# GRU prologue: bias loading and spreading rebuilt around one small DMA and a selector matmul, with the related start-up waits and query scaling moved between engines

A Trainium2 kernel in raw Bass, reviewed for correctness before it was run.

## The reference

~~~python
import numpy as np
import jax
import jax.numpy as jnp
def _softmax(x, axis=-1):
    return jax.nn.softmax(x, axis=axis)
def _gelu(x):
    return jax.nn.gelu(x, approximate=True)
def _silu(x):
    return jax.nn.silu(x)
def _sigmoid(x):
    return jax.nn.sigmoid(x)
def _layernorm(x, axis=-1, eps=1e-05):
    m = jnp.mean(x, axis=axis, keepdims=True)
    v = jnp.var(x, axis=axis, keepdims=True)
    return (x - m) / jnp.sqrt(v + eps)
def _scatter_add(tgt, idx, src, axis=0):
    return tgt.at[idx].add(src)
def _segment_sum(src, seg, n):
    return jax.ops.segment_sum(src, seg, n)
kernel_name = 'mk_cond_resid_d2_seqx_r4_4a3a72'
def setup_inputs(seed: int=0):
    np.random.seed(seed)
    _w = jnp.asarray
    def _rec_inputs():
        import jax
        import jax.numpy as jnp
        _rk = jax.random.key(seed)
        x = -1.394e-06 + 0.9999 * jax.random.normal(jax.random.fold_in(_rk, 1), (32, 64, 512), jnp.float32)
        _lenS = 64 - jax.random.randint(jax.random.fold_in(_rk, 7), (32,), 0, max(1, 64 // 4) + 1, jnp.int32)
        _lenS2 = 64 - jax.random.randint(jax.random.fold_in(_rk, 8), (32,), 0, max(1, 64 // 4) + 1, jnp.int32)
        cond_2048 = -0.00499425 + 1.0058 * jax.random.normal(jax.random.fold_in(_rk, 11), (32, 512), jnp.float32)
        return (x, cond_2048)
    x, cond_2048 = _rec_inputs()
    def _L0_cond_setup():
        import jax, jax.numpy as jnp
        import numpy as np
        B, T, D = (16, 128, 512)
        key = jax.random.key(seed)
        k0, k1, k2, k3 = jax.random.split(key, 4)
        scale = 1.0 / np.sqrt(D)
        return {'initial_state': jax.random.normal(k0, (B, D), jnp.float32), 'inputs': jax.random.normal(k1, (B, T, D), jnp.float32), 'W_ih': jax.random.normal(k2, (D, 3 * D), jnp.float32) * scale, 'W_hh': jax.random.normal(k3, (D, 3 * D), jnp.float32) * scale, 'b_ih': jnp.zeros((3 * D,), jnp.float32), 'b_hh': jnp.zeros((3 * D,), jnp.float32)}
    _L0_cond_all = _L0_cond_setup()
    _L0_cond_in = {k: v for k, v in _L0_cond_all.items() if k in ('W_ih', 'W_hh', 'b_ih', 'b_hh')}
    del _L0_cond_all
    def _L1_cond_setup():
        import jax, jax.numpy as jnp
        import numpy as np
        NUM_BLOCKS = 8
        NUM_LAYERS = 4
        EPS = 1e-06
        key = jax.random.key(seed)
        ks = jax.random.split(key, 6)
        B, S, H = (4, 1024, 512)
        inputs = jax.random.normal(ks[0], (B, S, H), dtype=jnp.float32)
        query_vectors = jax.random.normal(ks[1], (NUM_LAYERS, H), dtype=jnp.float32) * 0.01
        lim = float(np.sqrt(6.0 / (H + H)))
        Wk = jax.random.uniform(ks[2], (H, H), minval=-lim, maxval=lim, dtype=jnp.float32)
        Wo = jax.random.uniform(ks[3], (H, H), minval=-lim, maxval=lim, dtype=jnp.float32)
        rms_weight = jnp.ones((H,), dtype=jnp.float32)
        ln_gamma = jnp.ones((H,), dtype=jnp.float32)
        ln_beta = jnp.zeros((H,), dtype=jnp.float32)
        return {'inputs': inputs, 'layer_idx': 1, 'rms_weight': rms_weight, 'query_vectors': query_vectors, 'Wk': Wk, 'Wo': Wo, 'ln_gamma': ln_gamma, 'ln_beta': ln_beta}
    _L1_cond_all = _L1_cond_setup()
    _L1_cond_in = {k: v for k, v in _L1_cond_all.items() if k in ('rms_weight', 'Wk', 'Wo', 'ln_gamma', 'ln_beta')}
    del _L1_cond_all
    return {'x': x, 'cond_2048': cond_2048, 'L0_cond_W_ih': _L0_cond_in['W_ih'], 'L0_cond_W_hh': _L0_cond_in['W_hh'], 'L0_cond_b_ih': _L0_cond_in['b_ih'], 'L0_cond_b_hh': _L0_cond_in['b_hh'], 'L1_cond_rms_weight': _L1_cond_in['rms_weight'], 'L1_cond_Wk': _L1_cond_in['Wk'], 'L1_cond_Wo': _L1_cond_in['Wo'], 'L1_cond_ln_gamma': _L1_cond_in['ln_gamma'], 'L1_cond_ln_beta': _L1_cond_in['ln_beta']}
def reference(x, cond_2048, L0_cond_W_ih, L0_cond_W_hh, L0_cond_b_ih, L0_cond_b_hh, L1_cond_rms_weight, L1_cond_Wk, L1_cond_Wo, L1_cond_ln_gamma, L1_cond_ln_beta):
    import jax
    import jax.numpy as jnp
    def _L0_cond_ref(initial_state, inputs, W_ih, W_hh, b_ih, b_hh):
        import jax, jax.numpy as jnp
        import numpy as np
        B, T, D = (16, 128, 512)
        def cell(h, x):
            gi = x @ W_ih + b_ih
            gh = h @ W_hh + b_hh
            i_r, i_z, i_n = jnp.split(gi, 3, axis=-1)
            h_r, h_z, h_n = jnp.split(gh, 3, axis=-1)
            r = jax.nn.sigmoid(i_r + h_r)
            z = jax.nn.sigmoid(i_z + h_z)
            n = jnp.tanh(i_n + r * h_n)
            h_new = (1.0 - z) * n + z * h
            return (h_new, h_new)
        xs = jnp.swapaxes(inputs, 0, 1)
        _, hs = jax.lax.scan(cell, initial_state, xs)
        return jnp.swapaxes(hs, 0, 1)
    def _L1_cond_ref(inputs, layer_idx, rms_weight, query_vectors, Wk, Wo, ln_gamma, ln_beta):
        import jax, jax.numpy as jnp
        import numpy as np
        NUM_BLOCKS = 8
        NUM_LAYERS = 4
        EPS = 1e-06
        B, S, H = inputs.shape
        block_size = max(1, S // NUM_BLOCKS)
        n_blocks = S // block_size
        block_repr = inputs.reshape(B, n_blocks, block_size, H).sum(axis=2)
        keys = jnp.einsum('bnh,kh->bnk', block_repr, Wk)
        rms = jnp.sqrt(jnp.mean(keys * keys, axis=-1, keepdims=True) + EPS)
        keys = keys / rms * rms_weight
        q = query_vectors[layer_idx]
        scores = jnp.einsum('bnh,h->bn', keys, q)
        attn = jax.nn.softmax(scores, axis=-1)
        attended = jnp.einsum('bn,bnh->bh', attn, block_repr)
        attended = jnp.broadcast_to(attended[:, None, :], (B, S, H))
        proj = jnp.einsum('bsh,kh->bsk', attended, Wo)
        x = inputs + proj
        mu = jnp.mean(x, axis=-1, keepdims=True)
        var = jnp.mean((x - mu) ** 2, axis=-1, keepdims=True)
        out = (x - mu) / jnp.sqrt(var + EPS) * ln_gamma + ln_beta
        return out
    x = x + _L0_cond_ref(cond_2048, x, L0_cond_W_ih, L0_cond_W_hh, L0_cond_b_ih, L0_cond_b_hh)
    x = x + _L1_cond_ref(x, 1, L1_cond_rms_weight, cond_2048, L1_cond_Wk, L1_cond_Wo, L1_cond_ln_gamma, L1_cond_ln_beta)
    return x
_drawn_inputs = setup_inputs
def setup_inputs(seed=0):
    import zlib
    import numpy as np
    out = dict(_drawn_inputs(seed))
    spreads = {'L0_cond_b_ih': (0.0, 0.1),
     'L0_cond_b_hh': (0.0, 0.1),
     'L1_cond_rms_weight': (1.0, 0.2),
     'L1_cond_ln_gamma': (1.0, 0.2),
     'L1_cond_ln_beta': (0.0, 0.1)}
    factors = {}
    for name, (base, spread) in spreads.items():
        noise = np.random.default_rng([zlib.crc32(name.encode()), seed]).standard_normal(out[name].shape)
        drawn = base * np.exp(spread * noise) if base else spread * noise
        out[name] = jnp.asarray(drawn.astype(out[name].dtype))
    for name, factor in factors.items():
        out[name] = (out[name] * factor).astype(out[name].dtype)
    return out
~~~

## The kernel before

This version passed the check below.

Parts that the change does not touch are left out, as marked.

~~~python
from contextlib import ExitStack
import concourse.bass as bass
from concourse import mybir
F32 = mybir.dt.float32
F32R = mybir.dt.float32r
ALU = mybir.AluOpType
ACT = mybir.ActivationFunctionType
AX = mybir.AxisListType
B, T, D = 32, 64, 512
P = 128
NJ = D // P
G3 = 3 * P
Q = P // B
NQ = T // Q
S = 8
NB = T // S
NI = NQ // Q
EPS = 1e-6
def gru_block_attention(nc, x_tok_d, x_t_d, cond_d, w_ih_d, w_hh_d, b_ih_d, b_hh_rz_d, bias_d, recs_d, rows_d, wk_t_d,
                        wo_t_d, out):
    ctx = ExitStack()
    with ctx:
        def sb(name, shape, dt=F32):
            return ctx.enter_context(nc.sbuf_tensor(name, shape, dt))
        def pb(name):
            return ctx.enter_context(nc.psum_tensor(name, [P, 512], F32))
        def sem(name):
            return ctx.enter_context(nc.semaphore(name))
# ... lines 29 to 32 left out
        wo_t = sb("wo_t", [P, NJ, D])
        b_in = sb("b_in", [P, 3 * D])
        x1t = sb("x1t", [P, NQ, NJ, P])
        gcx = sb("gcx", [P, NQ, D])
        xt_hi = sb("xt_hi", [P, NJ, P], F32R)
        xt_lo = sb("xt_lo", [P, NJ, P], F32R)
        gi_tok = sb("gi_tok", [P, 2, G3])
        gi = sb("gi", [P, 2, Q * G3])
        hist = sb("hist", [P, S, P])
        turned = sb("turned", [P, S, P])
# ... lines 43 to 77 left out
        last_key, last_weight, first_weight = small[:, 0:2], small[:, 2:3], small[:, 3:4]
        last_var, last_rms, neg_max, odds_trash, weight_sum, denom = (small[:, c:c + 4] if c == 17 else small[:, c:c + 1] for c in (6, 7, 8, 17, 10, 11))
        cp_sums, cp_const, inv, inv_d = small[:, 12:14], small[:, 14:15], small[:, 15:16], small[:, 16:17]
        att_first, att_t, cp, cp_t, cp_sq, cp_beta = (end[:, c * P:(c + 1) * P] for c in range(6))
        gcp_own, gcp_all, cross_own, rstd_of, stats_trash = (end[:, c * P:(c + 4) * P] for c in range(6, 26, 4))
        cross, var, rstd, rstd_tok, s2c = (end[:, 26 * P + c * NQ:26 * P + (c + 1) * NQ] for c in range(5))
        keys_wq, b_of_tok, att_early, last_part = b_in[:, 0:D], b_in[:, D:D + P], b_in[:, D + P:D + 2 * P], b_in[:, D + 2 * P:D + 3 * P]
        gmask = b_in[:, 2 * D:3 * D].rearrange("p (j u) -> p j u", j=NJ)
        w_stage = gcx[:, 0:12, :].rearrange("p q n -> p (q n)").rearrange("p (k n) -> p k n", k=NJ)
        bias_in_rec = gcx[:, 12:14, :].rearrange("p q n -> p (q n)")[:, 0:6 * P]
        bias_rec = bias_in_rec[:, 0:D]
        zeros, rms_tok = gcx[:, 14, 0:P], gcx[:, 15, :]
        b_hh_rz = gi[:, 0, 0:2 * D].rearrange("p (j n) -> p j n", j=NJ)
        gates_ps, keys_ps = pb("gates_ps"), pb("keys_ps")
        gi_ps = [pb("gi_ps0"), pb("gi_ps1")]
        small_ps, third_ps, fourth_ps = pb("small_ps"), pb("third_ps"), pb("fourth_ps")
        first_ps = [pb("first_ps"), keys_ps, third_ps, fourth_ps]
        out_ps = [first_ps[0], third_ps, small_ps, gi_ps[1], gates_ps, gi_ps[0]]
        cross_ps = [keys_ps, gi_ps[0], keys_ps]
        parts_i = [(0,), (1,), (2, 3)]
        w_ih_in = [sem(f"w_ih_in{k}") for k in range(NJ)]
        w_hh_in = [sem(f"w_hh_in{k}") for k in range(NJ)]
        bias_in, consts_in, wk_in, wo_in, h0_in, b_in_loaded, x_first_in = (
            sem("bias_in"), sem("consts_in"), sem("wk_in"), sem("wo_in"), sem("h0_in"), sem("b_in_loaded"),
            sem("x_first_in"))
        x_t_in, x_tok_in, h_tok_in = sem("x_t_in"), sem("x_tok_in"), sem("h_tok_in")
        gi_moved = [sem("gi_moved0"), sem("gi_moved1")]
        zeros_made, made = sem("zeros_made"), sem("made")
        warmed, pe_warmed, bias_summed, first_laid, first_seeded = (
            sem("warmed"), sem("pe_warmed"), sem("bias_summed"), sem("first_laid"), sem("first_seeded"))
        wq_ready, beta_turned, gmask_made, step_made = (
            sem("wq_ready"), sem("beta_turned"), sem("gmask_made"), sem("step_made"))
        w_hi_ready, w_lo_ready, b_in_ready = sem("w_hi_ready"), sem("w_lo_ready"), sem("b_in_ready")
        x_hi_ready, x_lo_ready = sem("x_hi_ready"), sem("x_lo_ready")
        gi_done, gi_tok_ready = sem("gi_done"), sem("gi_tok_ready")
        gates_ready, ht_ready, seeded = sem("gates_ready"), sem("ht_ready"), sem("seeded")
        n_pre_ready = [sem("n_pre_ready0"), sem("n_pre_ready1")]
        rz_ready, n_ready, rh_ready = sem("rz_ready"), sem("n_ready"), sem("rh_ready")
        terms_ready, h_ready = sem("terms_ready"), sem("h_ready")
# ... lines 117 to 149 left out
        def chunk(w, k, j):
            return w[:, k, :].rearrange("p (g j u) -> p j g u", g=3, j=NJ)[:, j]
        def gi_cols(j):
            return slice(j * G3, (j + 1) * G3)
        def gates_bank(t):
# ... lines 155 to 172 left out
        def _(sp):
            def move_gi(i, s):
# ... lines 175 to 178 left out
                if j == 0 and not (isinstance(q, int) and q < 3):
                    wait(sp, x1t_ready, q - 1)
                sp.dma_start(gi[j * B:(j + 1) * B, slot, :], gi_tok[:, tok, :]).then_inc(gi_moved[tok], 16)
            def load_x_t(quad):
                wait(sp, x_hi_ready, quad - 1)
                sp.dma_start(x1t_of(quad), x_t_d[:, bass.ds(quad * NJ, NJ), :]).then_inc(x_t_in, 16)
            def load_x_tok(quad):
                wait(sp, x1_ready, quad)
                sp.dma_start(gcx_of(quad), x_tok_d[:, bass.ds(quad, 1), :]).then_inc(x_tok_in, 16)
            def move_h(quad, slot, j):
                if j == 0:
# ... lines 190 to 193 left out
            def steps(i, first=False, last=False):
                if last:
                    sp.wait_ge(wq_ready, 2)
                for s in range(S):
                    if first and s == 3:
                        sp.dma_start(wo_t[:], wo_t_d.rearrange("(k p) n -> p k n", p=P)).then_inc(wo_in, 16)
                    if first and s == 7:
                        sp.dma_start(wk_t[:], wk_t_d.rearrange("(k p) n -> p k n", p=P)).then_inc(wk_in, 16)
                    if s % Q == 0 and not last:
                        load_x_t(i * 2 + s // Q + 2)
# ... lines 204 to 208 left out
                        for j in range(NJ):
                            move_h(i * 2 + s // Q, s // Q, j)
            def load_w_ih(k):
                sp.dma_start(w_stage[:, k, :], w_ih_d[k * P:(k + 1) * P, :]).then_inc(w_ih_in[k], 16)
            def load_w_hh(k):
                sp.dma_start(w_hh[:, k, :], w_hh_d[k * P:(k + 1) * P, :]).then_inc(w_hh_in[k], 16)
            sp.dma_start(x1t[:, 0], x_t_d[:, 0:NJ, :]).then_inc(x_first_in, 16)
            load_w_ih(0)
            load_w_ih(1)
            for j in range(NJ):
                sp.dma_start(bias_in_rec[j * B:(j + 1) * B, :], bias_d[j:j + 1, :].broadcast_to([B, 6 * P])
                             ).then_inc(bias_in, 16)
            load_w_ih(2)
            load_x_t(1)
            load_w_ih(3)
            sp.dma_start(hist[:, S - 1, :], cond_d).then_inc(h0_in, 16)
            sp.wait_ge(w_ih_in[0], 16)
            load_w_hh(0)
            sp.wait_ge(w_ih_in[1], 16)
            load_w_hh(1)
            sp.wait_ge(w_ih_in[2], 16)
            load_w_hh(2)
            sp.wait_ge(w_ih_in[3], 16)
            load_w_hh(3)
            sp.wait_ge(w_hh_in[2], 16)
            sp.dma_start(b_in[:], b_ih_d.rearrange("j n -> (j n)")[None, :].broadcast_to([P, 3 * D])
                         ).then_inc(b_in_loaded, 16)
            sp.dma_start(b_hh_rz.rearrange("p j n -> p (j n)"), b_hh_rz_d[None, :].broadcast_to([P, 2 * D])
                         ).then_inc(b_in_loaded, 16)
            for j in range(NJ):
                sp.dma_start(recs[j * B:(j + 1) * B].rearrange("p c u -> p (c u)"),
                             recs_d[j:j + 1, :].broadcast_to([B, 4 * P])).then_inc(consts_in, 16)
            sp.dma_start(tok_consts[:].rearrange("p c n -> p (c n)"), rows_d[None, 0:2 * D].broadcast_to([P, 2 * D])
                         ).then_inc(consts_in, 16)
            sp.dma_start(rms_tok, rows_d[None, 2 * D:].broadcast_to([P, D])).then_inc(consts_in, 16)
            move_gi(0, -1)
            sp.wait_ge(w_lo_ready, NJ)
            sp.wait_ge(gates_ready, 1)
            steps(0, first=True)
            with sp.Fori(1, NB - 1) as i:
                steps(i)
            steps(NB - 1, last=True)
            for j in range(NJ):
                if j == 0:
                    sp.wait_ge(h_ready, 3 * T - 2)
                    sp.wait_ge(x1_ready, NQ - 1)
                sp.dma_start(h_tok[:, j * P:(j + 1) * P], hist[j * B:(j + 1) * B, Q:S, :]).then_inc(h_tok_in, 16)
            for quad in range(NQ):
                sp.wait_ge(out_ready, quad + 1)
                sp.dma_start(out[:, quad, :], gcx[:, quad, :]).then_inc(out_stored, 16)
            sp.wait_ge(out_stored, 16 * NQ)
        @block.gpsimd
        def _(pool):
            pool.memset(ident[:], 0.0).then_inc(made, 1)
            pool.memset(same_b[:], 0.0).then_inc(made, 1)
            pool.memset(tok_of_b[:], 0.0).then_inc(made, 1)
            pool.memset(own_n[:], 0.0).then_inc(made, 1)
            pool.memset(half[:], -0.5).then_inc(made, 1)
            pool.memset(key_ss[:], 0.0).then_inc(made, 1)
            pool.memset(key_dot[:], 0.0).then_inc(made, 1)
            pool.memset(sums_of, 1.0).then_inc(made, 1)
            pool.wait_ge(made, 8)
            pool.affine_select(out=ident[:], in_=ident[:], compare_op=ALU.not_equal, fill=1.0, base=0,
                               pattern=[[-1, P]], channel_multiplier=1).then_inc(made, 1)
            for g in range(NJ):
                rows = slice(g * B, (g + 1) * B)
                v = same_b[rows, :].rearrange("p (j b) -> p j b", j=NJ)
                w = tok_of_b[rows, :].rearrange("p (b t) -> p b t", t=Q)
                pool.wait_ge(made, 9 + 3 * g)
                pool.affine_select(out=v, in_=v, compare_op=ALU.not_equal, fill=1.0, base=0,
                                   pattern=[[0, NJ], [-1, B]], channel_multiplier=1).then_inc(made, 1)
                pool.wait_ge(made, 10 + 3 * g)
                pool.affine_select(out=w, in_=w, compare_op=ALU.not_equal, fill=1.0, base=0,
                                   pattern=[[-1, B], [0, Q]], channel_multiplier=1).then_inc(made, 1)
                pool.wait_ge(made, 11 + 3 * g)
                pool.memset(own_n[rows, g:g + 1], 1.0).then_inc(made, 1)
            def save_block(nb):
                wait(pool, br_ready, nb + 1)
                pool.tensor_copy(br_all[:, bass.ds(nb * P, P)], br_cur[:])
                pool.tensor_copy(br_t[:, :, bass.ds(nb * B, B)],
                                 br_turned[:].rearrange("p (k b) -> p k b", k=NJ)).then_inc(br_saved, 1)
            pool.wait_ge(made, 9 + 3 * NJ)
            pool.wait_ge(b_in_loaded, 32)
            for j in range(NJ):
                rz_cols = b_in[:, j * G3 + P:(j + 1) * G3]
                pool.tensor_tensor(rz_cols, rz_cols, b_hh_rz[:, j, :], ALU.add).then_inc(b_in_ready, 1)
            pool.wait_ge(b_in_ready, NJ)
            pool.wait_ge(consts_in, 16 * (NJ + 2))
            pool.tensor_tensor(wq, wq, rms_tok, ALU.mult).then_inc(wq_ready, 1)
            pool.tensor_tensor(wq_rec, wq_rec, rms_rec, ALU.mult).then_inc(wq_ready, 1)
            with pool.Fori(1, NB) as i:
                save_block(i - 1)
            pool.wait_ge(gi_tok_ready, T - Q)
            pool.tensor_tensor(gmask, gamma_rec[:, None, :].broadcast_to([P, NJ, P]),
                               own_n[:, :, None].broadcast_to([P, NJ, P]), ALU.mult).then_inc(gmask_made, 1)
            for group in range(2):
                pool.wait_ge(key_var_ready, group + 1)
                pool.tensor_tensor(key_rms[:, group:group + 1], key_ss[:, group:group + 1], half[:, 0:1], ALU.pow
                                   ).then_inc(key_rms_ready, 1)
            pool.wait_ge(last_var_ready, 1)
            pool.tensor_tensor(last_rms, last_var, half[:, 0:1], ALU.pow).then_inc(last_rms_ready, 1)
        @block.scalar
        def _(act):
            def split_x(quad):
                wait(act, x_t_in, quad * 16)
                wait(act, gi_done, (quad - 1) * Q)
                act.activation(xt_hi[:], x1t_of(quad), ACT.Copy).then_inc(x_hi_ready, 1)
            act.wait_ge(zeros_made, 1)
            act.activation(scalar_warm[:], zeros[:, 0:1], ACT.Sigmoid).then_inc(warmed, 1)
            for k in range(NJ):
                if k == NJ - 1:
                    act.wait_ge(pe_warmed, Q + 1)
                    split_x(1)
                act.wait_ge(w_ih_in[k], 16)
                act.activation(w_ih_hi[:, k, :], w_stage[:, k, :], ACT.Copy).then_inc(w_hi_ready, 1)
            act.wait_ge(first_seeded, Q)
            act.activation(bhh_n[:], bias_rec[:, 3 * P:], ACT.Copy)
            def seed_n():
                act.activation(gates_ps[:, 3 * P:], bhh_n[:], ACT.Copy).then_inc(seeded, 1)
            def seed_rz(i, s, t):
                if s % Q == 0:
                    for tok in range(2):
                        wait(act, gi_moved[tok], (i * 2 + s // Q) * 32)
                first = (s % Q) * G3
                act.activation(gates_ps[:, P:3 * P], gi[:, (s // Q) % 2, first + P:first + G3], ACT.Copy
                               ).then_inc(seeded, 1)
            def square_keys(group):
# ... lines 336 to 339 left out
            def token_stats(quad, trash=third_ps[:]):
                wait(act, x1_ready, quad + 1)
                act.activation(trash, gcx_of(quad), ACT.Copy, scale=-1.0 / D, accum_out=column(x_mean, quad)
                               ).then_inc(mean_ready, 1)
                wait(act, mean_ready, quad + 1)
                act.activation(trash, gcx_of(quad), ACT.Square, bias=column(x_mean, quad),
                               accum_out=column(s2_tok, quad)).then_inc(s2_ready, 1)
            def add_beta(quad):
# ... lines 348 to 352 left out
                for k in range(NJ):
                    ins = act.activation(tile[:, k, :], tile[:, k, :], ACT.Identity,
                                         bias=beta_t[:, k * B:k * B + 1])
                ins.then_inc(beta_added, 1)
            def sum_wo(first):
                act.wait_ge(wo_in, 16)
                for k in (first, first + 1):
                    ins = act.activation(wo_t[:, k, :], wo_t[:, k, :], ACT.Copy, accum_out=wo_sum[:, k:k + 1])
                ins.then_inc(wo_summed, 1)
            def centre_wo(first):
                if first == 0:
                    act.wait_ge(wo_summed, 2)
                    act.activation(wo_sum[:], wo_sum[:], ACT.Copy, scale=-1.0 / D).then_inc(wo_summed, 1)
                act.wait_ge(wo_summed, 3)
                for k in (first, first + 1):
                    ins = act.activation(wo_t[:, k, :], wo_t[:, k, :], ACT.Identity, bias=wo_sum[:, k:k + 1])
                ins.then_inc(wo_centred, 1)
            def move_s2(first, quads, bank, col):
                for g in range(NJ):
                    rows = slice(g * B, (g + 1) * B)
                    v = bank[rows, col:col + quads * Q].rearrange("p (i g t) -> p i g t", g=Q, t=Q)[:, :, g, :]
                    ins = act.activation(s2[rows, first:first + quads].rearrange("p (i t) -> p i t", t=Q), v,
                                         ACT.Copy, scale=1.0 / D)
                ins.then_inc(s2_moved, 1)
            def step(i, s, peeled=False, last=False):
                t = i * S + s
# ... lines 379 to 386 left out
                seeds = not (isinstance(t, int) and t < Q - 1)
                if seeds:
                    wait(act, rh_ready, t + 1)
                    seed_n()
                for number, c in enumerate((slice(0, B), slice(B, P))):
                    wait(act, n_pre_ready[number], t + 1)
                    act.activation(n[:, c], n[:, c], ACT.Tanh).then_inc(n_ready, 1)
                if seeds:
                    seed_rz(i, s + 1, t + 1)
                if s % Q == 2 and not last:
                    split_x(i * 2 + s // Q + 2)
                quad = i * 2 + s // Q - 1
                if peeled and s == S - 1:
                    act.wait_ge(beta_turned, 1)
                if last and s == 4:
                    square_keys(0)
                if last and s == 6:
                    square_keys(1)
                    act.wait_ge(key_sq_ready, 2)
                if s % Q == 2 and not (peeled and s < Q):
                    token_stats(quad)
                if s % Q == 3 and not (peeled and s < Q):
                    add_beta(quad)
                if last and s < 2:
# ... lines 411 to 413 left out
                if last and s == 4:
                    act.wait_ge(mask_laid, 1)
                    act.activation(b_of_tok, small_ps[:, 0:P], ACT.Copy).then_inc(mask_ready, 1)
                if last and s == 5:
                    add_beta(NQ - 2)
# ... lines 419 to 433 left out
            act.activation(odds[:, 0:1], early_neg_max[:], ACT.Sigmoid, bias=neg_max, scale=-1.0)
            act.activation(odds[:, 1:4], fourth_ps[:, 4:7], ACT.Sigmoid, bias=neg_max).then_inc(odds_ready, 1)
            act.wait_ge(last_dot_ready, 1)
            act.activation(cp_sq, keys_ps[:, 0:P], ACT.Square, accum_out=last_key[:, 0:1]).then_inc(last_sq_ready, 1)
# ... lines 438 to 441 left out
            act.wait_ge(last_proj_ready, 1)
            act.activation(cp, gates_ps[:, 0:P], ACT.Copy, scale=last_weight).then_inc(cp_step, 1)
            act.activation(scalar_warm[:], half[:, 0:1], ACT.Sqrt, scale=-1.0).then_inc(warmed, 1)
            act.wait_ge(cp_ready, 1)
            act.wait_ge(last_sq_ready, 1)
# ... lines 447 to 454 left out
            def keep_rstd(part):
                owns = parts_i[part]
                act.wait_ge(rstd_laid, part + 1)
                act.activation(rstd_tok[:, owns[0] * Q:(owns[-1] + 1) * Q],
                               fourth_ps[:, P + owns[0] * Q:P + (owns[-1] + 1) * Q], ACT.Copy).then_inc(rstd_kept, 1)
            root(0)
            act.wait_ge(gcp_laid, 1)
            act.activation(gcp_all, gates_ps[:], ACT.Copy, scale=inv).then_inc(gcp_kept, 1)
            keep_rstd(0)
            root(1)
# ... lines 465 to 470 left out
        def _(pe):
# ... lines 472 to 486 left out
            def keys(group, part):
                if part == 0:
                    pe.wait_ge(gi_tok_ready, T - 1 - Q + group)
                    pe.wait_ge(wk_in, 16)
                    pe.wait_ge(br_saved, (4, NB - 1)[group])
                rows = slice(0, (4 - group) * B)
# ... lines 493 to 497 left out
            def step(i, s, first=False, last=False):
# ... lines 499 to 502 left out
                for k in range(NJ):
# ... lines 504 to 507 left out
                    for j in range(NJ):
                        mm = pe.matmul(gates_bank(t)[j * B:(j + 1) * B, P:], before[:, k * B:(k + 1) * B],
                                       chunk(w_hh, k, j), start=False, stop=(k == NJ - 1), skip_group_check=True)
                mm.then_inc(gates_ready, 1)
                if not (last and t + 5 >= T):
# ... lines 513 to 515 left out
                if last and s == 3:
                    pe.matmul(small_ps[:, 0:P], tok_of_b[0:B, :], same_b[0:B, :], start=True, stop=True
                              ).then_inc(mask_laid, 1)
                if last and s == 5:
                    pe.wait_ge(early_score_ready, 1)
                    pe.matmul(keys_ps[:, 0:4], same_b[:], early_n, start=True, stop=True).then_inc(early_ps_ready, 1)
                if last and s == 6:
                    pe.wait_ge(s2_split, 1)
                    pe.wait_ge(mask_ready, 1)
                    lay_s2(0, NQ - Q, small_ps, P)
            def lay_s2(first, quads, bank, col):
                pe.matmul(bank[:, col:col + quads * Q], b_of_tok,
                          s2_steps[:, first:first + quads, :].rearrange("p q t -> p (q t)"), start=True, stop=True
                          ).then_inc(s2_laid, 1)
            pe.wait_ge(zeros_made, 2)
            for t in (1, 3, 2, 0):
                pe.matmul(first_ps[t][:], xt_hi[:, 0, :], xt_hi[:], start=True, stop=True).then_inc(pe_warmed, 1)
            def keep_warm(times):
                for _ in range(times):
                    mm = pe.matmul(gates_ps[:], xt_hi[:, 0, :], xt_hi[:], start=True, stop=True)
                return mm
            keep_warm(7).then_inc(pe_warmed, 1)
            pe.wait_ge(x_first_in, 16)
            for k in range(NJ):
                pe.wait_ge(w_ih_in[k], 16)
                for t in range(Q):
                    if k == 2:
                        pe.wait_ge(first_seeded, t + 1)
                    for j in range(NJ):
                        mm = pe.matmul(first_ps[t][j * B:(j + 1) * B, 0:G3], x1t[:, 0, k, t::Q],
                                       w_stage[:, k, gi_cols(j)], start=False, stop=False, skip_group_check=True)
                    if k == 1:
                        mm.then_inc(first_laid, 1)
            pe.wait_ge(made, 9 + 3 * NJ)
            pe.wait_ge(w_hi_ready, NJ)
            gi_chunk(Q, Q, 1, lo_last=True)
            for s in range(S):
                step(0, s, first=True)
            with pe.Fori(1, NB - 1) as i:
                for s in range(S):
                    step(i, s)
            for s in range(S):
                step(NB - 1, s, last=True)
            def lay_x1(quad):
                bank = out_ps[quad % len(out_ps)]
                if quad == NQ - 1:
# ... lines 562 to 569 left out
                for k in range(NJ):
                    pe.matmul(v[:, k], x1t[:, quad, k, :], ident[:], is_transpose=True, start=(k == 0), stop=False,
                              skip_group_check=True)
            def recurrence_layout(dst, stationary, w):
                for k in range(NJ):
# ... lines 575 to 584 left out
            pe.matmul(fourth_ps[:, 0:NB], same_b[:], score_n[:].rearrange("p h n -> p (h n)"),
                      start=True, stop=True).then_inc(scores_ps_ready, 1)
            pe.wait_ge(s2_moved, 1)
            pe.wait_ge(beta_added, NQ)
# ... lines 589 to 598 left out
            pe.wait_ge(odds_ready, 1)
            pe.matmul(fourth_ps[:, 0:2], same_b[:], last_key, start=True, stop=True).then_inc(last_sums_ready, 1)
            lay_x1(2)
            pe.wait_ge(att_t_ready, 1)
# ... lines 603 to 630 left out
            pe.wait_ge(cp_beta_ready, 2)
            pe.matmul(fourth_ps[:, 0:2], same_b[:], cp_sums, start=True, stop=True).then_inc(cp_summed, 1)
            pe.wait_ge(gcp_ready, 1)
            pe.matmul(gates_ps[:], same_b[:], gcp_own, start=True, stop=True).then_inc(gcp_laid, 1)
            cross_sums(1, 1)
            pe.wait_ge(cp_const_ready, 1)
# ... lines 637 to 664 left out
        def _(dve):
# ... lines 666 to 710 left out
            def keys_dot(group):
                rows = slice(0, (4 - group) * B)
                dve.wait_ge(key_sq_ready, group + 1)
                dve.wait_ge(wq_ready, 2)
                wait(dve, key_dot_ready, group)
                dve.tensor_tensor_reduce(keys_wq[rows, :], gi_ps[group][rows, :], wq[rows, :], 1.0, 0.0, ALU.mult,
                                         ALU.add, key_dot[rows, group:group + 1]).then_inc(key_dot_ready, 1)
            def score_keys():
# ... lines 719 to 722 left out
                dve.tensor_tensor(score_n[:], score[:, :, None].broadcast_to([P, 2, NJ]),
                                  own_n[:, None, :].broadcast_to([P, 2, NJ]), ALU.mult).then_inc(score_ready, 1)
            def step(i, s, peeled=False, last=False):
                t = i * S + s
# ... lines 727 to 750 left out
                turn_state(t, s, 2)
                if peeled and s == 0:
                    dve.wait_ge(b_in_ready, 1)
                    keep_gi(Q, Q)
                if peeled and s < Q - 1:
                    dve.wait_ge(b_in_ready, s + 2)
                if tt == 0 and not (peeled and s < Q):
                    wait(dve, x1t_ready, quad)
                if not (last and t + 5 >= T):
                    keep_gi(t + 5, s + 5)
                if tt == 2 and not last:
                    split_x(quad + 2)
                if tt == Q - 1:
                    add_turned(quad, slot)
                if peeled and s == 3:
                    dve.wait_ge(consts_in, 16 * (NJ + 2))
                    dve.transpose(beta_t[:], beta_rec).then_inc(beta_turned, 1)
                if peeled and s < Q:
                    return
                if last and s == 2:
                    dve.tensor_reduce(last_part, x1t[:, NQ - 1].rearrange("p k (b t) -> p (k b) t", t=Q), AX.X,
                                      ALU.add).then_inc(pre_step, 1)
                if last and s == 4:
                    keys_dot(0)
                    key_var(0)
                if last and s == 5:
                    dve.wait_ge(early_ps_ready, 1)
                    dve.tensor_reduce(early_neg_max[:], keys_ps[:, 0:4], AX.X, ALU.max, negate=True
                                      ).then_inc(early_max_ready, 1)
                if tt == 0:
# ... lines 781 to 813 left out
            def early_scores():
# ... lines 815 to 817 left out
                dve.wait_ge(early_step, 1)
                dve.tensor_scalar(early_n, own_n[:], score[:, 0:1], None, ALU.mult).then_inc(early_score_ready, 1)
            def early_attention():
                dve.wait_ge(early_odds_ready, 1)
# ... lines 822 to 827 left out
                dve.wait_ge(early_weights_ready, 1)
                dve.tensor_scalar(att_early, br_all[:, 0:P], early_weights[:, 0:1], None, ALU.mult).then_inc(early_step, 1)
                for nb in range(1, 4):
                    dve.wait_ge(early_step, 3 + nb)
# ... lines 832 to 834 left out
            def last_step():
# ... lines 836 to 839 left out
                dve.wait_ge(rh_ready, T)
                dve.tensor_tensor(n[:], r, gi[:, 1, (Q - 1) * G3:(Q - 1) * G3 + P], ALU.add).then_inc(n_pre_ready[0], 1)
                dve.tensor_tensor(zh[:], z, hist[:, S - 2, :], ALU.mult).then_inc(terms_ready, 1)
                dve.wait_ge(scores_ps_ready, 1)
                dve.tensor_reduce(neg_max, fourth_ps[:, 0:NB - 1], AX.X, ALU.max, negate=True
                                  ).then_inc(max_ready, 1)
                dve.wait_ge(n_ready, 2 * T - 1)
# ... lines 847 to 852 left out
            def split_s2(first, end_):
                dve.wait_ge(step_made, 1)
                dve.wait_ge(s2_ready, end_)
                dve.tensor_tensor(s2_steps[:, first:end_, :], s2_tok[:, first:end_, None].broadcast_to([P, end_ - first, Q]),
                                  step_of_tok[:, None, :].broadcast_to([P, end_ - first, Q]), ALU.mult
                                  ).then_inc(s2_split, 1)
            def split_w(k):
                dve.wait_ge(w_hi_ready, k + 1)
                dve.tensor_tensor(w_ih_lo[:, k, :], w_stage[:, k, :], w_ih_hi[:, k, :].bitcast(F32),
                                  ALU.subtract).then_inc(w_lo_ready, 1)
            dve.memset(zeros, 0.0).then_inc(zeros_made, 1)
            dve.wait_ge(zeros_made, 1)
            dve.tensor_copy(xt_hi[:], zeros[:, None, :].broadcast_to([P, NJ, P])).then_inc(zeros_made, 1)
            split_w(0)
            dve.wait_ge(bias_in, 16 * NJ)
            dve.tensor_tensor(bias_rec[:, P:3 * P], bias_rec[:, P:3 * P], bias_in_rec[:, D:], ALU.add
                              ).then_inc(bias_summed, 1)
            dve.wait_ge(bias_summed, 1)
            for t in range(Q):
                dve.wait_ge(first_laid, t + 1)
                dve.tensor_tensor(first_ps[t][:], first_ps[t][:], bias_rec, ALU.add).then_inc(first_seeded, 1)
            split_w(1)
            split_x(1)
            split_w(2)
            split_w(3)
            dve.wait_ge(h0_in, 16)
            for c in parts:
                dve.transpose(turned[:, S - 1, c], hist[:, S - 1, c]).then_inc(ht_ready, 1)
            for s in range(S):
                step(0, s, peeled=True)
            with dve.Fori(1, NB - 1) as i:
                for s in range(S):
                    step(i, s)
            for s in range(S - 1):
                step(NB - 1, s, last=True)
            last_step()
            dve.wait_ge(ht_ready, 3 * T + 1)
# ... lines 890 to 904 left out
            dve.wait_ge(early_step, 7)
            dve.tensor_scalar(att_first, att_early, weights[:, 0:1], None, ALU.mult).then_inc(att_step, 1)
            att_block(4)
            dve.wait_ge(last_keys_ready, 1)
# ... lines 909 to 937 left out
            dve.wait_ge(cp_beta_ready, 1)
            dve.tensor_scalar(cp_sums[:, 1:2], cp_sums[:, 1:2], inv, None, ALU.mult).then_inc(cp_beta_ready, 1)
            dve.tensor_scalar(inv_d, inv, 1.0 / D, None, ALU.mult).then_inc(denom_step, 1)
            dve.wait_ge(gmask_made, 1)
            dve.tensor_tensor(gcp_own.rearrange("p (j u) -> p j u", j=NJ), gmask,
                              cp[:, None, :].broadcast_to([P, NJ, P]), ALU.mult).then_inc(gcp_ready, 1)
            def add_const(first, end_):
                dve.wait_ge(cp_const_ready, 1)
# ... lines 946 to 1012 left out
def kernel(**inputs):
    import numpy as _np
    import concourse.bacc as _bacc
    from concourse import mybir as _mybir
# ... lines 1017 to 1019 left out
    def by_chunk(a, gates):
        return a.reshape(-1, 3, NJ, P)[:, list(gates)].transpose(0, 2, 1, 3)
    b_hh = by_chunk(inputs["L0_cond_b_hh"], (0, 1, 2))[0]
    b_ih = by_chunk(inputs["L0_cond_b_ih"], (2, 0, 1)).reshape(NJ, G3)
    rms, gamma, beta = (inputs[f"L1_cond_{name}"] for name in ("rms_weight", "ln_gamma", "ln_beta"))
    laid_out = {
        "x_tok": x.reshape(B, NQ, Q, D).transpose(0, 2, 1, 3).reshape(P, NQ, D),
        "x_t": x.reshape(B, NQ, Q, NJ, NJ, B).transpose(3, 5, 1, 4, 0, 2).reshape(P, NQ * NJ, P),
        "cond": cond.reshape(B, NJ, P).transpose(1, 0, 2).reshape(P, P),
        "w_ih": by_chunk(inputs["L0_cond_W_ih"], (2, 0, 1)).reshape(D, 3 * D), "w_hh": inputs["L0_cond_W_hh"],
        "b_ih": b_ih,
        "b_hh_rz": b_hh[:, 0:2].reshape(-1),
        "bias": _np.concatenate([b_ih, b_hh[:, 2], b_hh[:, 0], b_hh[:, 1]], axis=1),
        "recs": _np.concatenate([a.reshape(NJ, P) for a in (gamma, beta, cond[1], rms)], axis=1),
        "rows": _np.concatenate([gamma, cond[1], rms]),
        "wk_t": inputs["L1_cond_Wk"].transpose(1, 0), "wo_t": inputs["L1_cond_Wo"].transpose(1, 0),
    }
    for name in ("w_ih", "w_hh", "wk_t", "wo_t"):
        w = laid_out[name]
        laid_out[name] = w.reshape(NJ, NJ, B, w.shape[1]).transpose(1, 0, 2, 3).reshape(w.shape)
    arrays, args = {}, []
    for name, a in laid_out.items():
        a = _np.ascontiguousarray(a)
        arrays[f"in_{name}_dram"] = a
        args.append(nc.dram_tensor(f"in_{name}_dram", a.shape, _mybir.dt.from_np(a.dtype), kind="ExternalInput").ap())
    args.append(nc.dram_tensor("out_dram", (P, NQ, D), F32, kind="ExternalOutput").ap())
    gru_block_attention(nc, *args)
    r = _run(nc, [arrays], core_ids=[0])
    got = r.results[0]["out_dram"].reshape(B, Q, NQ, D)
    return _np.ascontiguousarray(got.transpose(0, 2, 1, 3)).reshape(B, T, D)
~~~

## The change

The change replaces the wide broadcast DMAs of the GRU biases with one 8-row load. A 0/1 selector matmul sums the input and hidden biases and spreads them over the four 32-partition chunks. The result seeds one of the first four gate banks directly, is copied out once for the other three, and is copied by ScalarE into the token-layout bias `b_in`. The query scaling moves from GpSimd to VectorE, and the PE warm-up and seeding waits are renumbered to shorten the prologue.

~~~diff
--- before.py
+++ after.py
@@ -15,9 +15,9 @@
 S = 8
 NB = T // S
 NI = NQ // Q
 EPS = 1e-6
-def gru_block_attention(nc, x_tok_d, x_t_d, cond_d, w_ih_d, w_hh_d, b_ih_d, b_hh_rz_d, bias_d, recs_d, rows_d, wk_t_d,
+def gru_block_attention(nc, x_tok_d, x_t_d, cond_d, w_ih_d, w_hh_d, bias_d, recs_d, rows_d, wk_t_d,
                         wo_t_d, out):
     ctx = ExitStack()
     with ctx:
         def sb(name, shape, dt=F32):
@@ -83,12 +83,10 @@
         cross, var, rstd, rstd_tok, s2c = (end[:, 26 * P + c * NQ:26 * P + (c + 1) * NQ] for c in range(5))
         keys_wq, b_of_tok, att_early, last_part = b_in[:, 0:D], b_in[:, D:D + P], b_in[:, D + P:D + 2 * P], b_in[:, D + 2 * P:D + 3 * P]
         gmask = b_in[:, 2 * D:3 * D].rearrange("p (j u) -> p j u", j=NJ)
         w_stage = gcx[:, 0:12, :].rearrange("p q n -> p (q n)").rearrange("p (k n) -> p k n", k=NJ)
-        bias_in_rec = gcx[:, 12:14, :].rearrange("p q n -> p (q n)")[:, 0:6 * P]
-        bias_rec = bias_in_rec[:, 0:D]
-        zeros, rms_tok = gcx[:, 14, 0:P], gcx[:, 15, :]
-        b_hh_rz = gi[:, 0, 0:2 * D].rearrange("p (j n) -> p j n", j=NJ)
+        bias_rows, bias_rec = gcx[:, 12, :], gcx[:, 13, :]
+        zeros, own_rows, rms_tok = gcx[:, 14, 0:P], gcx[:, 14, P:2 * P], gcx[:, 15, :]
         gates_ps, keys_ps = pb("gates_ps"), pb("keys_ps")
         gi_ps = [pb("gi_ps0"), pb("gi_ps1")]
         small_ps, third_ps, fourth_ps = pb("small_ps"), pb("third_ps"), pb("fourth_ps")
         first_ps = [pb("first_ps"), keys_ps, third_ps, fourth_ps]
@@ -96,16 +94,17 @@
         cross_ps = [keys_ps, gi_ps[0], keys_ps]
         parts_i = [(0,), (1,), (2, 3)]
         w_ih_in = [sem(f"w_ih_in{k}") for k in range(NJ)]
         w_hh_in = [sem(f"w_hh_in{k}") for k in range(NJ)]
-        bias_in, consts_in, wk_in, wo_in, h0_in, b_in_loaded, x_first_in = (
-            sem("bias_in"), sem("consts_in"), sem("wk_in"), sem("wo_in"), sem("h0_in"), sem("b_in_loaded"),
+        bias_in, consts_in, wk_in, wo_in, h0_in, x_first_in = (
+            sem("bias_in"), sem("consts_in"), sem("wk_in"), sem("wo_in"), sem("h0_in"),
             sem("x_first_in"))
         x_t_in, x_tok_in, h_tok_in = sem("x_t_in"), sem("x_tok_in"), sem("h_tok_in")
         gi_moved = [sem("gi_moved0"), sem("gi_moved1")]
-        zeros_made, made = sem("zeros_made"), sem("made")
-        warmed, pe_warmed, bias_summed, first_laid, first_seeded = (
-            sem("warmed"), sem("pe_warmed"), sem("bias_summed"), sem("first_laid"), sem("first_seeded"))
+        zeros_made, bias_cleared, own_made, made = sem("zeros_made"), sem("bias_cleared"), sem("own_made"), sem("made")
+        warmed, pe_warmed, bias_laid, bias_kept, first_laid, first_seeded = (
+            sem("warmed"), sem("pe_warmed"), sem("bias_laid"), sem("bias_kept"), sem("first_laid"),
+            sem("first_seeded"))
         wq_ready, beta_turned, gmask_made, step_made = (
             sem("wq_ready"), sem("beta_turned"), sem("gmask_made"), sem("step_made"))
         w_hi_ready, w_lo_ready, b_in_ready = sem("w_hi_ready"), sem("w_lo_ready"), sem("b_in_ready")
         x_hi_ready, x_lo_ready = sem("x_hi_ready"), sem("x_lo_ready")
@@ -214,11 +213,8 @@
                 sp.dma_start(w_hh[:, k, :], w_hh_d[k * P:(k + 1) * P, :]).then_inc(w_hh_in[k], 16)
             sp.dma_start(x1t[:, 0], x_t_d[:, 0:NJ, :]).then_inc(x_first_in, 16)
             load_w_ih(0)
             load_w_ih(1)
-            for j in range(NJ):
-                sp.dma_start(bias_in_rec[j * B:(j + 1) * B, :], bias_d[j:j + 1, :].broadcast_to([B, 6 * P])
-                             ).then_inc(bias_in, 16)
             load_w_ih(2)
             load_x_t(1)
             load_w_ih(3)
             sp.dma_start(hist[:, S - 1, :], cond_d).then_inc(h0_in, 16)
@@ -230,12 +226,8 @@
             load_w_hh(2)
             sp.wait_ge(w_ih_in[3], 16)
             load_w_hh(3)
             sp.wait_ge(w_hh_in[2], 16)
-            sp.dma_start(b_in[:], b_ih_d.rearrange("j n -> (j n)")[None, :].broadcast_to([P, 3 * D])
-                         ).then_inc(b_in_loaded, 16)
-            sp.dma_start(b_hh_rz.rearrange("p j n -> p (j n)"), b_hh_rz_d[None, :].broadcast_to([P, 2 * D])
-                         ).then_inc(b_in_loaded, 16)
             for j in range(NJ):
                 sp.dma_start(recs[j * B:(j + 1) * B].rearrange("p c u -> p (c u)"),
                              recs_d[j:j + 1, :].broadcast_to([B, 4 * P])).then_inc(consts_in, 16)
             sp.dma_start(tok_consts[:].rearrange("p c n -> p (c n)"), rows_d[None, 0:2 * D].broadcast_to([P, 2 * D])
@@ -258,8 +250,16 @@
                 sp.dma_start(out[:, quad, :], gcx[:, quad, :]).then_inc(out_stored, 16)
             sp.wait_ge(out_stored, 16 * NQ)
         @block.gpsimd
         def _(pool):
+            pool.memset(bias_rows, 0.0).then_inc(bias_cleared, 1)
+            pool.memset(own_rows, 0.0).then_inc(own_made, 1)
+            own = own_rows[0:2 * NJ, :].rearrange("p (j b) -> p j b", j=NJ)
+            for half_ in range(2):
+                pool.wait_ge(own_made, 1 + half_)
+                pool.affine_select(out=own, in_=own, compare_op=ALU.not_equal, fill=1.0, base=-NJ * half_,
+                                   pattern=[[-1, NJ], [0, B]], channel_multiplier=1).then_inc(own_made, 1)
+            pool.wait_ge(own_made, 3)
             pool.memset(ident[:], 0.0).then_inc(made, 1)
             pool.memset(same_b[:], 0.0).then_inc(made, 1)
             pool.memset(tok_of_b[:], 0.0).then_inc(made, 1)
             pool.memset(own_n[:], 0.0).then_inc(made, 1)
@@ -286,17 +286,8 @@
                 wait(pool, br_ready, nb + 1)
                 pool.tensor_copy(br_all[:, bass.ds(nb * P, P)], br_cur[:])
                 pool.tensor_copy(br_t[:, :, bass.ds(nb * B, B)],
                                  br_turned[:].rearrange("p (k b) -> p k b", k=NJ)).then_inc(br_saved, 1)
-            pool.wait_ge(made, 9 + 3 * NJ)
-            pool.wait_ge(b_in_loaded, 32)
-            for j in range(NJ):
-                rz_cols = b_in[:, j * G3 + P:(j + 1) * G3]
-                pool.tensor_tensor(rz_cols, rz_cols, b_hh_rz[:, j, :], ALU.add).then_inc(b_in_ready, 1)
-            pool.wait_ge(b_in_ready, NJ)
-            pool.wait_ge(consts_in, 16 * (NJ + 2))
-            pool.tensor_tensor(wq, wq, rms_tok, ALU.mult).then_inc(wq_ready, 1)
-            pool.tensor_tensor(wq_rec, wq_rec, rms_rec, ALU.mult).then_inc(wq_ready, 1)
             with pool.Fori(1, NB) as i:
                 save_block(i - 1)
             pool.wait_ge(gi_tok_ready, T - Q)
             pool.tensor_tensor(gmask, gamma_rec[:, None, :].broadcast_to([P, NJ, P]),
@@ -312,17 +303,25 @@
             def split_x(quad):
                 wait(act, x_t_in, quad * 16)
                 wait(act, gi_done, (quad - 1) * Q)
                 act.activation(xt_hi[:], x1t_of(quad), ACT.Copy).then_inc(x_hi_ready, 1)
+            def keep_b_in(j):
+                for g in range(NJ):
+                    ins = act.activation(b_in[g * B:(g + 1) * B, gi_cols(j)], bias_rec[j * B:(j + 1) * B, 0:G3], ACT.Copy)
+                ins.then_inc(b_in_ready, 1)
+            act.wait_ge(bias_cleared, 1)
+            act.dma_start(bias_rows[0:2 * NJ, :], bias_d).then_inc(bias_in, 16)
             act.wait_ge(zeros_made, 1)
             act.activation(scalar_warm[:], zeros[:, 0:1], ACT.Sigmoid).then_inc(warmed, 1)
             for k in range(NJ):
                 if k == NJ - 1:
-                    act.wait_ge(pe_warmed, Q + 1)
+                    act.wait_ge(pe_warmed, Q)
                     split_x(1)
                 act.wait_ge(w_ih_in[k], 16)
                 act.activation(w_ih_hi[:, k, :], w_stage[:, k, :], ACT.Copy).then_inc(w_hi_ready, 1)
-            act.wait_ge(first_seeded, Q)
+            act.wait_ge(bias_kept, 1)
+            for j in range(2):
+                keep_b_in(j)
             act.activation(bhh_n[:], bias_rec[:, 3 * P:], ACT.Copy)
             def seed_n():
                 act.activation(gates_ps[:, 3 * P:], bhh_n[:], ACT.Copy).then_inc(seeded, 1)
             def seed_rz(i, s, t):
@@ -392,8 +391,10 @@
                     wait(act, n_pre_ready[number], t + 1)
                     act.activation(n[:, c], n[:, c], ACT.Tanh).then_inc(n_ready, 1)
                 if seeds:
                     seed_rz(i, s + 1, t + 1)
+                if peeled and s < 2:
+                    keep_b_in(s + 2)
                 if s % Q == 2 and not last:
                     split_x(i * 2 + s // Q + 2)
                 quad = i * 2 + s // Q - 1
                 if peeled and s == S - 1:
@@ -527,29 +528,35 @@
                 pe.matmul(bank[:, col:col + quads * Q], b_of_tok,
                           s2_steps[:, first:first + quads, :].rearrange("p q t -> p (q t)"), start=True, stop=True
                           ).then_inc(s2_laid, 1)
             pe.wait_ge(zeros_made, 2)
-            for t in (1, 3, 2, 0):
+            for t in (1, 2, 0):
                 pe.matmul(first_ps[t][:], xt_hi[:, 0, :], xt_hi[:], start=True, stop=True).then_inc(pe_warmed, 1)
             def keep_warm(times):
                 for _ in range(times):
                     mm = pe.matmul(gates_ps[:], xt_hi[:, 0, :], xt_hi[:], start=True, stop=True)
                 return mm
-            keep_warm(7).then_inc(pe_warmed, 1)
+            keep_warm(3)
+            pe.wait_ge(own_made, 3)
+            pe.wait_ge(bias_in, 16)
+            pe.matmul(first_ps[Q - 1][:], own_rows, bias_rows, start=True, stop=True).then_inc(bias_laid, 1)
+            keep_warm(1).then_inc(pe_warmed, 1)
             pe.wait_ge(x_first_in, 16)
             for k in range(NJ):
                 pe.wait_ge(w_ih_in[k], 16)
                 for t in range(Q):
-                    if k == 2:
+                    if k == 0 and t == Q - 1:
+                        pe.wait_ge(bias_kept, 1)
+                    if k == 1 and t < Q - 1:
                         pe.wait_ge(first_seeded, t + 1)
                     for j in range(NJ):
                         mm = pe.matmul(first_ps[t][j * B:(j + 1) * B, 0:G3], x1t[:, 0, k, t::Q],
                                        w_stage[:, k, gi_cols(j)], start=False, stop=False, skip_group_check=True)
-                    if k == 1:
+                    if k == 0 and t < Q - 1:
                         mm.then_inc(first_laid, 1)
-            pe.wait_ge(made, 9 + 3 * NJ)
             pe.wait_ge(w_hi_ready, NJ)
             gi_chunk(Q, Q, 1, lo_last=True)
+            pe.wait_ge(made, 9 + 3 * NJ)
             for s in range(S):
                 step(0, s, first=True)
             with pe.Fori(1, NB - 1) as i:
                 for s in range(S):
@@ -761,8 +768,12 @@
                 if tt == 2 and not last:
                     split_x(quad + 2)
                 if tt == Q - 1:
                     add_turned(quad, slot)
+                if peeled and s == 2:
+                    dve.wait_ge(consts_in, 16 * (NJ + 2))
+                    dve.tensor_tensor(wq, wq, rms_tok, ALU.mult).then_inc(wq_ready, 1)
+                    dve.tensor_tensor(wq_rec, wq_rec, rms_rec, ALU.mult).then_inc(wq_ready, 1)
                 if peeled and s == 3:
                     dve.wait_ge(consts_in, 16 * (NJ + 2))
                     dve.transpose(beta_t[:], beta_rec).then_inc(beta_turned, 1)
                 if peeled and s < Q:
@@ -862,16 +873,15 @@
                                   ALU.subtract).then_inc(w_lo_ready, 1)
             dve.memset(zeros, 0.0).then_inc(zeros_made, 1)
             dve.wait_ge(zeros_made, 1)
             dve.tensor_copy(xt_hi[:], zeros[:, None, :].broadcast_to([P, NJ, P])).then_inc(zeros_made, 1)
-            split_w(0)
-            dve.wait_ge(bias_in, 16 * NJ)
-            dve.tensor_tensor(bias_rec[:, P:3 * P], bias_rec[:, P:3 * P], bias_in_rec[:, D:], ALU.add
-                              ).then_inc(bias_summed, 1)
-            dve.wait_ge(bias_summed, 1)
-            for t in range(Q):
+            dve.wait_ge(bias_laid, 1)
+            dve.tensor_copy(bias_rec, first_ps[Q - 1][:]).then_inc(bias_kept, 1)
+            dve.wait_ge(bias_kept, 1)
+            for t in range(Q - 1):
                 dve.wait_ge(first_laid, t + 1)
                 dve.tensor_tensor(first_ps[t][:], first_ps[t][:], bias_rec, ALU.add).then_inc(first_seeded, 1)
+            split_w(0)
             split_w(1)
             split_x(1)
             split_w(2)
             split_w(3)
@@ -1026,11 +1036,11 @@
         "x_tok": x.reshape(B, NQ, Q, D).transpose(0, 2, 1, 3).reshape(P, NQ, D),
         "x_t": x.reshape(B, NQ, Q, NJ, NJ, B).transpose(3, 5, 1, 4, 0, 2).reshape(P, NQ * NJ, P),
         "cond": cond.reshape(B, NJ, P).transpose(1, 0, 2).reshape(P, P),
         "w_ih": by_chunk(inputs["L0_cond_W_ih"], (2, 0, 1)).reshape(D, 3 * D), "w_hh": inputs["L0_cond_W_hh"],
-        "b_ih": b_ih,
-        "b_hh_rz": b_hh[:, 0:2].reshape(-1),
-        "bias": _np.concatenate([b_ih, b_hh[:, 2], b_hh[:, 0], b_hh[:, 1]], axis=1),
+        "bias": _np.concatenate([
+            _np.concatenate([b_ih, _np.zeros_like(b_ih[:, 0:P])], axis=1),
+            _np.concatenate([_np.zeros_like(b_ih[:, 0:P]), b_hh[:, 0], b_hh[:, 1], b_hh[:, 2]], axis=1)], axis=0),
         "recs": _np.concatenate([a.reshape(NJ, P) for a in (gamma, beta, cond[1], rms)], axis=1),
         "rows": _np.concatenate([gamma, cond[1], rms]),
         "wk_t": inputs["L1_cond_Wk"].transpose(1, 0), "wo_t": inputs["L1_cond_Wo"].transpose(1, 0),
     }
~~~

## The check

The check is the build for the chip, then a run in the instruction-level simulator with its race detector on. The run must end, and the outputs must be finite and agree with the reference within bounds. The ways it can end:

A. it passes
B. a data race: two accesses to the same memory (SBUF, PSUM or DRAM) that nothing orders, a PSUM bank conflict among them
C. a semaphore race: a wait that different increments can meet, or an increment or clear that is not ordered with a wait and can change what the wait sees
D. deadlock or hang: instructions wait on each other for ever, whether the build finds the cycle, the simulator stops, or the run times out
E. NaN or inf turns up in an output or on the way
F. wrong values: finite, but they differ from the reference by more than the check allows
G. a read of memory that was never written or still holds another tile's data, or an access out of bounds
H. the build refuses the kernel: no space, an operand or instruction that the hardware rules do not allow, or a check of the builder such as low-precision accumulation
I. the chip stops the program with an error

## The review, before the run

**Bias values.** `own` is 1 where `p - j - 4*half_` is 0, so row k feeds chunk k (k<4) or chunk k-4. Output partition j*32+b is therefore bias row j plus row 4+j. Row j is `[b_ih n,r,z | 0]` and row 4+j is `[0 | b_hh r,z,n]`. The sum is `[b_ih n, r sum, z sum, b_hh n]`, the old `bias_rec`. Host arrays are (4,512)+(4,512)=(8,512). The argument order still matches the signature after two inputs are dropped.

**Uninitialised reads.** The matmul contracts 128 rows. `pool.memset(bias_rows, 0.0)` and `pool.memset(own_rows, 0.0)` cover all of them. The DMA waits for `bias_cleared`, and PE waits for `own_made` 3 and `bias_in` 16. The two in-place selects wait for `own_made` 1 and 2.

**PSUM.** `first_ps[3]` gets a full-bank `start=True` matmul, which writes all 512 columns and sets their written bits, so later `start=False` matmuls add to the bias. Banks 0 to 2 get zeros the same way. By the Trainium skill's PSUM page, VectorE writes leave those bits alone, so the in-place bias add stays valid.
- DVE reads bank 3 after `bias_laid`. PE returns to it only after `bias_kept`.
- DVE adds to bank t after `first_laid` t+1. PE's k=1 pass waits for `first_seeded` t+1.
- The last `keep_warm(1)` writes `gates_ps`, another bank.

**Counts.** `first_laid` and `first_seeded` now reach 3, and the shown waits ask at most 3. `pe_warmed` is 3+1=4, and ACT waits for `Q`=4. The last increment follows every warm-up read of `xt_hi`, so `split_x(1)` cannot overwrite it early. `made` is 8+1+12=21, equal to `9 + 3 * NJ`. `consts_in` is six DMAs, 96. Each changed semaphore has one incrementing engine or one DMA.

**Deadlock.** PE's prologue needs Pool's selector, ACT's early DMA and DVE's copy, none of which waits for a later PE result. ACT produces `b_in_ready` 1 and 2 before its steps, 3 at the end of step 0 and 4 at the end of step 1. DVE asks for 1 and 2 in step 0, 3 in step 1 and 4 in step 2. ACT's step 0 needs only DVE's step 0 work done before those waits. SP issues the constants before `move_gi(0, -1)`, so DVE's new step 2 wait is met.

**Removed Pool waits (least trusted place).** Pool no longer waits for `consts_in` or the final `made`, yet `gmask` reads `gamma_rec` and `own_n` and overwrites part of `b_in`. The wait right before it is `pool.wait_ge(gi_tok_ready, T - Q)`.
- DVE waited for `consts_in` in steps 2 and 3 before most of those increments.
- DVE waited for `b_in_ready` 4 as well, covering ACT's writes.
- PE waited for `made` 21 before `step(0, 0)`, and that order reaches DVE through `gates_ready` and the gates.

All 60 kept chunks must precede Pool, so the order holds transitively.

**Moved `made` wait.** PE now runs `gi_chunk` before it. The input projection needs only the split x and W, while `ident` and `same_b` appear later. The body of `gi_chunk` is not shown, which leaves a small doubt.

**Scratch in `gcx`.** Slots 12 to 15 are disjoint from `w_stage` (0 to 11). ACT reads `bias_rec` until step 1 and DVE reads `rms_tok` in step 2. `load_x_tok` waits for `x1_ready` to reach `quad`, that is for the quad before, far later, and the last trip also waits for `wq_ready` 2. `gi` slot 0 is no longer staging, which removes a hazard.

**Build rules.** `keep_b_in` copies 32 partitions from quadrant j to quadrant g on ScalarE, one input, aligned starts. All 4×4 blocks of `b_in` get written. One increment on the last of four in-order copies matches `add_beta`. A DMA from ACT is an ordinary HWDGE DMA.

**Numerics.** Only the order of fp32 additions changes.

Chances: A 0.89, B 0.03, C 0.01, D 0.02, E 0.01, F 0.02, G 0.01, H 0.01, I 0.00.
Forecast: A

## The result

The version passed the check. It also gave the right result on a Trainium2 chip.

## Why

**The bank seeded by a matmul.** `pe.matmul(first_ps[Q - 1][:], own_rows, bias_rows, start=True, stop=True)` fills all 128 partitions and 512 columns of bank 3, so the later `start=False` matmuls add onto the bias.
- The matmul contracts 128 rows although only 8 hold biases. `pool.memset(bias_rows, 0.0)` and `pool.memset(own_rows, 0.0)` cover the rest. Clearing only the 8 loaded rows would have left unwritten memory under the matmul, which the simulator fills with NaN.
- The DMA into `bias_rows` follows `act.wait_ge(bias_cleared, 1)`. PE waits for `own_made` 3 (one memset, two selects) and `bias_in` 16. Without the first wait the memset could land on loaded biases.

**PE and DVE on the first four banks.** In code order, PE lays the bias, then runs k=0 on banks 0, 1 and 2, then stops before bank 3.
- DVE copies bank 3 out after `bias_laid`. PE returns to it only after `pe.wait_ge(bias_kept, 1)`. Dropping that wait would let PE write the bank while DVE reads it.
- DVE adds to bank t after `first_laid` t+1, and PE comes back at k=1 after `first_seeded` t+1. Both counts end at 3.
- DVE's first wait on PE, `bias_laid`, is met by a PE matmul that precedes all of this, so there is no cycle.
- The Trainium skill's PSUM page says VectorE writes leave the written bits alone. The `start=True` warm-up matmuls set them on banks 0 to 2, so the in-place add survives.

**Warm-up count.** Three warm-up matmuls and the last `keep_warm(1)` give `pe_warmed` 4, and ACT asks for `Q`. Leaving the old `Q + 1` would have stopped ACT before its fourth `w_hi_ready`, for which PE waits in `pe.wait_ge(w_hi_ready, NJ)`: a hang.

**`b_in` from ScalarE.** ACT gives `b_in_ready` 1 and 2 before its steps, 3 after the tanh of step 0 and 4 after the tanh of step 1. DVE asks for 1 and 2 in step 0, 3 in step 1 and 4 in step 2. Every demand for 3 or 4 comes one step after the one whose tanh precedes the increment, so DVE does not wait on ACT work that needs DVE's own later instructions.

**Query scaling on DVE.** The two multiplies stand above `if peeled and s < Q:` with its `return`. Below it they would never run in step 2, and `sp.wait_ge(wq_ready, 2)` and the same wait in `keys_dot` would hang. Their constants are issued by SP before `move_gi(0, -1)`, behind waits on weight DMAs and, in `load_x_t(1)`, a wait for `x_hi_ready` 0, which needs no increment.

**Pool's dropped waits.** `gmask` overwrites `b_in[:, 2 * D:3 * D]` and reads `own_n` and `gamma_rec`. `pool.wait_ge(gi_tok_ready, T - Q)` asks for 60, the kept chunks of tokens 4 to 63.
- The last reads of `b_in` as the bias lie before it (later reads are of scratch kept in the same memory), and so do DVE's waits on `consts_in` and `b_in_ready`.
- PE's wait for `made` 21 before `step(0, 0)` carries Pool's own earlier writes to that point through the gates. The race detector reported nothing here.

**Not settled.** The bodies of `gi_chunk`, `keep_gi` and parts of each `step` are not printed, so the step-level ordering is partly inferred from the pass. No variant with one of these waits removed was run; each slip above is reasoned, not run.

## On a chip

The version also gave the right result on a Trainium2 chip, so the simulator's pass was borne out there once. In general a simulator pass leaves open real engine timing and the state that earlier kernels leave in PSUM; the skill's PSUM page says the written bits persist between kernels, and the code shown starts the four seeded banks with `start=True`, so they do not depend on that state.

## The review in hindsight

The review forecast A and was right. The step that decided it was tracing the seeding handshake and the new counts with numbers: `bias_laid` and `bias_kept` around bank 3, `first_laid` and `first_seeded` at 3, and `pe_warmed` at 4 against ACT's `Q`. It also found the place with the thinnest ordering, Pool's removed waits, and closed it through `gi_tok_ready` 60 instead of stopping at the missing line.

One step was taken too quickly: "Only the order of fp32 additions changes." The bias sum also moved from a VectorE add to a TensorE matmul with a 0/1 selector, so the claim assumes that fp32 operands pass through the PE without loss. Nothing shown states that. The passing check shows only that any difference stays within the bounds. Another step was short: "SP issues the constants before `move_gi(0, -1)`" settles the DVE wait only together with the fact that SP's waits before that point are on weight loads, apart from the wait for count 0 in `load_x_t(1)`.

## What to carry to other kernels

When a few rows are spread by a selector matmul, check that every contracted row of both operands was written, not just the rows that hold data. When a prologue is reordered, recount each semaphore from zero and compare it with every wait, since a wait left above the count its semaphore reaches is a hang. When a wait is removed, list what it protected and find the chain through other engines that still orders each item. An in-place VectorE add between accumulating matmuls needs a matmul that set the written bits first, and a wait in each direction around the add.
